# A change to a kernel

A Trainium2 kernel in raw Bass. Each change is traced through the code before it is run; then its result is given, and at the end why.

## The inputs

The reference program's inputs, by name, type and shape:

~~~text
dense_ctx: float32 [2048, 16]
ids: int32 [2048, 40]
tbl_0: float32 [1250, 32]
tbl_1: float32 [1250, 32]
tbl_2: float32 [125000, 32]
tbl_3: float32 [125000, 32]
tbl_4: float32 [125000, 32]
tbl_5: float32 [1250, 32]
tbl_6: float32 [1000, 32]
tbl_7: float32 [125000, 32]
tbl_8: float32 [12500, 32]
tbl_9: float32 [12500, 32]
tbl_10: float32 [1000, 32]
tbl_11: float32 [1250, 32]
tbl_12: float32 [125000, 32]
tbl_13: float32 [1250, 32]
tbl_14: float32 [12500, 32]
tbl_15: float32 [1250, 32]
tbl_16: float32 [12500, 32]
tbl_17: float32 [12500, 32]
tbl_18: float32 [1000, 32]
tbl_19: float32 [1000, 32]
tbl_20: float32 [1250, 32]
tbl_21: float32 [1000, 32]
tbl_22: float32 [125000, 32]
tbl_23: float32 [12500, 32]
tbl_24: float32 [12500, 32]
tbl_25: float32 [1250, 32]
tbl_26: float32 [1250, 32]
tbl_27: float32 [1000, 32]
tbl_28: float32 [1250, 32]
tbl_29: float32 [12500, 32]
tbl_30: float32 [1000, 32]
tbl_31: float32 [1250, 32]
tbl_32: float32 [12500, 32]
tbl_33: float32 [1000, 32]
tbl_34: float32 [1250, 32]
tbl_35: float32 [12500, 32]
tbl_36: float32 [1000, 32]
tbl_37: float32 [12500, 32]
tbl_38: float32 [1250, 32]
tbl_39: float32 [1250, 32]
W_top1: float32 [796, 512]
b_top1: float32 [512]
W_top2: float32 [512, 256]
b_top2: float32 [256]
W_top3: float32 [256, 1]
L0_rec_bilinear_matrices: float32 [780, 32, 32]
~~~

## The kernel

This version passes the check below.

~~~python
from contextlib import ExitStack
import numpy as np
import concourse.bass as bass
from concourse import mybir
P = 128
BATCH = 2048
FIELDS = 40
EMB = 32
DENSE = 16
HID1 = 512
HID2 = 256
CHUNK = 256
BT = CHUNK // P
CHUNKS = BATCH // CHUNK
PER = P // EMB
BLOCKS = FIELDS // PER
SMALL_ROWS = 1000
SMALL = [6, 10, 18, 19, 21, 27, 30, 33]
HOT = len(SMALL) // PER
LARGE = [f for f in range(FIELDS) if f not in SMALL]
ORDER = SMALL + LARGE
GATHERED = BLOCKS - HOT
WAYS = 4
QT = 2
LAST_TARGETS = [1, 2, 3, 0, *range(HOT + 2, BLOCKS)]
GROUPS = [(n, m) for n in range(BLOCKS) for m in (LAST_TARGETS if n + 1 == BLOCKS else range(n + 1))]
NG = len(GROUPS)
FIRST = [n * (n + 1) // 2 for n in range(BLOCKS)]
def members(g):
    n, m = GROUPS[g]
    return range(PER if m < n else PER - 1)
PAIRS = [(PER * n + a, PER * m + s) for g, (n, m) in enumerate(GROUPS) for a in members(g) for s in range(PER)
         if m < n or a < s]
PLACE = {pair: k for k, pair in enumerate(PAIRS)}
WCOLS = (1 + len(PAIRS)) * EMB
PIECE = 30
PIECES = len(PAIRS) // PIECE
RAW = PIECE * EMB
RAW_RING = 8
RAW_LEAD = 3
ZK = 8
ZT = (NG + ZK - 1) // ZK
H1T = HID1 // P
H2T = HID2 // P
ROWS_PER_BLOCK = PER * BT
ROWS_OF_IDS = len(SMALL) * BT
FULL = 16
PROD_RING = 5
BURST = 4
E_RING = 4
E_USES = GATHERED // E_RING
HL_RING = 2
S_RING = 4
S_SLOT = [0, 1, 2, 3, 0, 1, 2, 0, 1, 3]
S_RANK = [S_SLOT[:n].count(S_SLOT[n]) for n in range(BLOCKS)]
S_USES = [S_SLOT.count(slot) for slot in range(S_RING)]
X_SLOTS = BLOCKS + 1
ALU = mybir.AluOpType
ACT = mybir.ActivationFunctionType
F32 = mybir.dt.float32
F32R = mybir.dt.float32r
F16 = mybir.dt.float16
I32 = mybir.dt.int32
assert len(PAIRS) == PIECE * PIECES and NG % 2 and NG % ZK == ZK - 1 and DENSE == 4 * PER and CHUNKS % 2 == 0
def x_slot(n, par):
    return par if n == 0 else n + 1
def tile_end(g, a):
    n, m = GROUPS[g]
    return (PLACE[PER * n + a, PER * m + PER - 1] + 2) * EMB
def pieces_of_tile(g, a):
    return (tile_end(g, a) - EMB - 1) // RAW + 1
SPLIT_START = 8
SPLIT_AFTER = [0] * NG
for g in range(PIECES - SPLIT_START):
    SPLIT_AFTER[2 * g + 1] = 1
SPLIT_BY = [SPLIT_START + sum(SPLIT_AFTER[:g]) for g in range(NG)]
assert all(SPLIT_BY[g] >= pieces_of_tile(g, members(g)[-1]) for g in range(NG))
assert SPLIT_BY[-1] + SPLIT_AFTER[-1] == PIECES
TURN_STEP = {4: 2, 5: 6, 6: 12, 7: 20, 8: 28, 9: 36}
FIRST_TURN_STEP = {3: 2, 4: 6, 5: 10, 6: 18, 7: 22, 8: 30, 9: 36}
NEXT_TURN_STEP = {0: 38, 1: 48, 2: 50, 3: 54}
def turns_at(step, first, last):
    own = [(0, n) for n, at in (FIRST_TURN_STEP if first else TURN_STEP).items() if at == step]
    return own + [(1, n) for n, at in NEXT_TURN_STEP.items() if at == step and not last]
def turns_by(c, step):
    own = FIRST_TURN_STEP if c == 0 else TURN_STEP
    ahead = NEXT_TURN_STEP if c + 1 < CHUNKS else {}
    return c * BLOCKS + BLOCKS - len(own) + sum(at <= step for at in [*own.values(), *ahead.values()])
LOOK_UP_STEP = {14: 0, 15: 1, 22: 2, 23: 3, 39: 4, 40: 5, 43: 6, 44: 7}
BUILD_LEAD = 3
BUILD_AFTER = {step - BUILD_LEAD: f for step, f in LOOK_UP_STEP.items()}
MASK_AFTER = {16: 0, 24: 1, 41: 2, 45: 3}
OH_RING = 2
def pairs_by(c, step):
    return (min(c + 1, CHUNKS - 1) * 2 * HOT) + (sum(at < step for at in LOOK_UP_STEP) // 2 if c + 1 < CHUNKS else 2 * HOT)
def t_slot(c, g):
    return (c * NG + g) % 3 if c + 1 < CHUNKS else 1 + g % 2
def t_free(c, g):
    return c * NG + g - (2 if c + 1 < CHUNKS else 1)
Z_TWICE = 3
def z_place(T, par):
    return T + Z_TWICE * par if T < Z_TWICE else T + Z_TWICE
def keep_step(T):
    return (T + 1) * ZK + 2
MLP_ITEMS = H1T + H2T + 1
MLP_DEPTH = [ZT] * H1T + [H1T] * H2T + [H2T]
MLP_UNITS = [(n, k) for n in range(MLP_ITEMS) for k in range(MLP_DEPTH[n])]
def dealt(units, counts):
    part, given = {step: [] for step in range(NG)}, 0
    for step, count in counts:
        part[step] = units[given:given + count]
        given += len(part[step])
    assert given == len(units)
    return part
MLP_PART = dealt(MLP_UNITS, [*zip(range(ZK - 1, NG, 4), (4, 3, 4, 3, 4, 3, 4, 3, 2, 2, 2, 2)), (NG - 2, H2T)])
LAST_PART = dealt(MLP_UNITS, zip(range(3, 28, 4), MLP_DEPTH))
OWN_FROM = 28
EARLY = [(n, k) for k in range(ZT - 1) for n in range(H1T)]
EARLY_PART = dealt(EARLY, [(step, H1T) for step in range(OWN_FROM + 3, NG, 4)])
assert all(keep_step(k) <= step for step in EARLY_PART for n, k in EARLY_PART[step])
for part in MLP_PART, LAST_PART:
    assert all(n >= H1T or k < Z_TWICE or step < keep_step(k) for step in range(NG) for n, k in part[step])
assert not any(LAST_PART[step] for step in range(OWN_FROM, NG))
def build_tower(nc, t_ids, t_hot_ids, t_hot, tables, t_m, t_w1, t_w2, t_cols, t_dense, t_ident, t_pick, t_spread, t_out, t_qp, t_rows):
    with ExitStack() as ctx:
        def sb(name, shape, dt=F32):
            return ctx.enter_context(nc.sbuf_tensor(name, shape, dt))
        def sem(name):
            return ctx.enter_context(nc.semaphore(name))
        W = sb("W", [P, WCOLS], F32R)
        S = sb("S", [P, S_RING, PER, CHUNK], F32R)
        X = sb("X", [P, X_SLOTS, CHUNK])
        E = sb("E", [P, E_RING, BT, PER * EMB])
        HL = sb("HL", [P, HL_RING, 2, CHUNK], F32R)
        T = sb("T", [P, len(SMALL), QT, 2, P], F32R)
        qp = sb("qp", [P, 2, 2, 2, CHUNK], F16)
        apart = sb("apart", [P, QT, CHUNK], F16)
        oh = sb("oh", [P, OH_RING, QT, CHUNK], F32R)
        picked = sb("picked", [P, PER, CHUNK])
        prod = sb("prod", [P, PROD_RING, PER, CHUNK])
        z = sb("z", [P, ZT + Z_TWICE, CHUNK])
        stage = sb("stage", [P, ZT * HID1 + H1T * HID2])
        cols = sb("cols", [P, H1T + 2 * H2T + 2 * QT + 1])
        dense = sb("dense", [P, CHUNK])
        idx = [sb(f"idx{p}", [P, BT * GATHERED * PER], I32) for p in range(2)]
        ident = sb("ident", [P, P])
        picks = sb("picks", [P, 3 * EMB - PER])
        h1 = sb("h1", [P, H1T, CHUNK])
        h2 = sb("h2", [P, H2T, CHUNK])
        y = sb("y", [1, CHUNK])
        b1, b2, w3 = cols[:, 0:H1T], cols[:, H1T:H1T + H2T], cols[:, H1T + H2T:H1T + 2 * H2T]
        first_col = H1T + 2 * H2T
        q_of, minus_q, way_of = (cols[:, first_col:first_col + QT], cols[:, first_col + QT:first_col + 2 * QT],
                                 cols[:, first_col + 2 * QT:])
        pick, place = picks[:, 0:2 * EMB - PER], picks[:, 2 * EMB - PER:]
        w1 = stage[:, 0:ZT * HID1].rearrange("p (t h) -> p t h", t=ZT)
        w2 = stage[:, ZT * HID1:].rearrange("p (t h) -> p t h", t=H1T)
        half = [slice(s * (P // 2), (s + 1) * (P // 2)) for s in range(2)]
        raw = [stage[half[s % 2], s // 2 * RAW:(s // 2 + 1) * RAW] for s in range(RAW_RING)]
        assert RAW_RING // 2 * RAW <= ZT * HID1 + H1T * HID2
        hot_raw = z[:, 0:len(SMALL), :].rearrange("p f (t w) -> p f t w", t=QT)
        ids_int = h1[:, 0, 0:P].bitcast(I32)
        qp_int = h1[:, 1:3, 0:P].bitcast(I32)
        qp_half = h1[:, 3, 0:P].bitcast(F16).rearrange("p (w b) -> p w b", w=2)
        oh_first = W[:, WCOLS - len(SMALL) * QT * CHUNK:].rearrange("p (f t b) -> p f t b", f=len(SMALL), t=QT)
        first_ways = [qp[:, b, :, :, :].rearrange("p w f b -> p (w f) b") for b in range(HOT)]
        spread = X[0:ROWS_OF_IDS, X_SLOTS - 4:, :].rearrange("p s b -> p (s b)").bitcast(F16).rearrange("p (r b) -> p r b", b=P)
        t_ps = ctx.enter_context(nc.psum_tensor("t_ps", [P, 3, PER, CHUNK], F32))
        side_ps = ctx.enter_context(nc.psum_tensor("side_ps", [P, 2 * CHUNK], F32))
        acc_ps = ctx.enter_context(nc.psum_tensor("acc_ps", [P, 2 * CHUNK], F32))
        turn_ps, z_ps, mlp_ps = side_ps[:, 0:CHUNK], acc_ps[:, 0:CHUNK], acc_ps[:, CHUNK:]
        banks = [side_ps[:, :].rearrange("p (f b) -> p f b", f=2), t_ps[:, 2, 0:2, :]]
        hot_ids_in = sem("hot_ids_in")
        cols_in = sem("cols_in")
        consts_in = sem("consts_in")
        hot_in = [sem(f"hot_in{b}") for b in range(HOT)]
        mlp_in = sem("mlp_in")
        raw_in = [sem(f"raw_in{s}") for s in range(RAW_RING)]
        idx_in = [sem(f"idx_in{p}") for p in range(2)]
        spread_in = sem("spread_in")
        q_spread = sem("q_spread")
        way_spread = sem("way_spread")
        ways_kept = sem("ways_kept")
        qp_in = [sem(f"qp_in{p}") for p in range(2)]
        dense_in = sem("dense_in")
        gathered = [sem(f"gathered{s}") for s in range(E_RING)]
        y_out = sem("y_out")
        y_free = sem("y_free")
        qp_cut = sem("qp_cut")
        qp_made = sem("qp_made")
        qp_out = sem("qp_out")
        hot_heads = sem("hot_heads")
        hot_split = sem("hot_split")
        heads_split = sem("heads_split")
        weights_split = sem("weights_split")
        turned = sem("turned")
        turn_free = sem("turn_free")
        tails = sem("tails")
        rows_out = [sem(f"rows_out{s}") for s in range(HL_RING)]
        s_in = [sem(f"s_in{s}") for s in range(S_RING)]
        apart_done = sem("apart_done")
        oh_built = sem("oh_built")
        oh_used = sem("oh_used")
        masked = sem("masked")
        t_ready = sem("t_ready")
        mul_done = sem("mul_done")
        summed = sem("summed")
        z_kept = sem("z_kept")
        z_last = sem("z_last")
        mlp_ready = sem("mlp_ready")
        mlp_kept = sem("mlp_kept")
        def turn_of(c, n):
            return c * BLOCKS + n
        def mask_of(c, k):
            return c * 2 * HOT + k
        def look_up_of(c, f):
            return c * PER * HOT + f
        block = ctx.enter_context(nc.Block())
        @block.sync
        def _(sp):
            def load_ids(c):
                sp.dma_start(idx[c % 2][:, :], t_ids[c]).then_inc(idx_in[c % 2], FULL)
            def load_top():
                sp.wait_ge(weights_split, PIECES)
                sp.dma_start(w1, t_w1.rearrange("(t p) h -> p t h", p=P)).then_inc(mlp_in, FULL)
                sp.dma_start(w2, t_w2.rearrange("(t p) h -> p t h", p=P)).then_inc(mlp_in, FULL)
            def load_dense(c):
                sp.dma_start(dense[:, :], t_dense[c]).then_inc(dense_in, FULL)
            def load_qp(c, k):
                sp.wait_ge(masked, mask_of(c, k) - 1)
                sp.dma_start(qp[:, k % 2, :, :, :], t_qp[c, k].partition_broadcast(P)).then_inc(qp_in[k % 2], FULL)
            def load_s(c, n):
                slot, ring = S_SLOT[n], n % HL_RING
                sp.wait_ge(tails, turn_of(c, n) + 1)
                sp.dma_start(t_rows[n].rearrange("a d h b -> (a d) (h b)"),
                             HL[:, ring, :, :].rearrange("p h b -> p (h b)").bitcast(F32)).then_inc(rows_out[ring], FULL)
                sp.wait_ge(rows_out[ring], (turn_of(c, n) // HL_RING + 1) * FULL)
                if S_RANK[n]:
                    before = max(m for m in range(n) if S_SLOT[m] == slot)
                    sp.wait_ge(t_ready, c * NG + FIRST[before] + before + 1)
                elif c:
                    before = max(m for m in range(BLOCKS) if S_SLOT[m] == slot)
                    sp.wait_ge(t_ready, (c - 1) * NG + FIRST[before] + before + 1)
                for quadrant in range(P // EMB):
                    sp.dma_start(S[quadrant * EMB:(quadrant + 1) * EMB, slot, :, :].bitcast(F32),
                                 t_rows[n, :, :, quadrant % 2].rearrange("a d b -> d a b")).then_inc(s_in[slot], FULL)
            def store_y(c):
                sp.wait_ge(mlp_kept, (c + 1) * MLP_ITEMS)
                sp.dma_start(t_out[c], y[:, :]).then_inc(y_out, FULL)
            def free_y(c):
                sp.wait_ge(y_out, (c + 1) * FULL)
                sp.sem_inc(y_free, 1)
            sp.dma_start(ids_int, t_hot_ids).then_inc(hot_ids_in, FULL)
            load_ids(0)
            sp.dma_start(spread.rearrange("p r b -> p (r b)"), t_spread).then_inc(spread_in, FULL)
            sp.dma_start(cols[:, :], t_cols).then_inc(cols_in, FULL)
            sp.sem_inc(y_free, 1)
            sp.wait_ge(qp_made, 2)
            for w in range(2):
                sp.dma_start(t_qp[:, :, w].rearrange("c k f (h y) -> (c k) (f h y)", y=P), qp_half[:, w, :]).then_inc(qp_out, FULL)
            sp.dma_start(picks[:, :], t_pick).then_inc(consts_in, FULL)
            sp.dma_start(ident[:, :], t_ident).then_inc(consts_in, FULL)
            for n in range(HOT + 2):
                load_s(0, n)
                if n == 1:
                    load_ids(1)
                    load_dense(0)
            sp.wait_ge(qp_out, 2 * FULL)
            load_qp(1, 0)
            load_qp(1, 1)
            for n in range(HOT + 2, 7):
                load_s(0, n)
            load_qp(1, 2)
            for c in range(CHUNKS):
                last = c + 1 == CHUNKS
                if c > 0:
                    if not last:
                        load_qp(c + 1, 0)
                        load_qp(c + 1, 1)
                    load_s(c, 4)
                    sp.wait_ge(z_last, c)
                    load_dense(c)
                    if c > 1:
                        free_y(c - 2)
                    load_s(c, 5)
                    load_s(c, 6)
                load_s(c, 7)
                if c > 0 and not last:
                    load_qp(c + 1, 2)
                load_s(c, 8)
                if not last:
                    load_qp(c + 1, 3)
                load_s(c, 9)
                if c == 0:
                    load_top()
                if c + 2 < CHUNKS:
                    load_ids(c + 2)
                if not last:
                    for n in range(HOT + 2):
                        load_s(c + 1, n)
                if c > 0:
                    store_y(c - 1)
            free_y(CHUNKS - 2)
            store_y(CHUNKS - 1)
            sp.wait_ge(y_out, CHUNKS * FULL)
        @block.gpsimd
        def _(pool):
            def gather_chunk(c, par, first):
                for e in range(GATHERED):
                    if e >= E_RING:
                        pool.wait_ge(turned, turn_of(c, HOT + e - E_RING) + 1)
                    elif not first:
                        pool.wait_ge(turned, turn_of(c - 1, HOT + e + E_RING) + 1)
                    for bt in range(BT):
                        for s in range(PER):
                            f = e * PER + s
                            pool.indirect_dma_start(
                                out=E[:, e % E_RING, bt, s * EMB:(s + 1) * EMB], out_offset=None,
                                in_=tables[f],
                                in_offset=bass.IndirectOffsetOnAxis(
                                    ap=idx[par][:, bt * GATHERED * PER + f:bt * GATHERED * PER + f + 1], axis=0),
                            ).then_inc(gathered[e % E_RING], FULL)
            for c in range(CHUNKS):
                pool.wait_ge(idx_in[c % 2], (c // 2 + 1) * FULL)
                gather_chunk(c, c % 2, c == 0)
        @block.tensor
        def _(pe):
            def turn(c, n, pairs, first=False):
                pe.wait_ge(masked, pairs)
                if n >= HOT:
                    e = n - HOT
                    pe.wait_ge(gathered[e % E_RING], (c * E_USES + e // E_RING + 1) * ROWS_PER_BLOCK * FULL)
                if not first:
                    pe.wait_ge(turn_free, turn_of(c, n))
                if n < HOT:
                    for s in range(PER):
                        last = pe.matmul(turn_ps[s * EMB:(s + 1) * EMB, 0:CHUNK], place, picked[:, s, :], start=True, stop=True)
                else:
                    for bt in range(BT):
                        last = pe.transpose(turn_ps[:, bt * P:(bt + 1) * P], E[:, e % E_RING, bt, :], ident[:, :])
                last.then_inc(turned, 1)
            def look_up(c, f, turns, first=False):
                k = f // 2
                if f % 2 == 0 and not first:
                    pe.wait_ge(masked, mask_of(c, k))
                elif f % 2 == 0 and k >= len(banks):
                    pe.wait_ge(masked, k - len(banks) + 1)
                if f % 2 == 0 and turns:
                    pe.wait_ge(turn_free, turns)
                pe.wait_ge(oh_built, look_up_of(c, f) + 1)
                bank = banks[k % 2 if first else 0][:, f % 2, :]
                hits = oh_first[:, f, :, :] if first else oh[:, f % OH_RING, :, :]
                terms = [(t, part) for t in range(QT) for part in range(2)]
                for t, part in terms:
                    last = pe.matmul(bank, T[:, f, t, part, :], hits[:, t, :],
                                     start=((t, part) == terms[0]), stop=((t, part) == terms[-1]))
                last.then_inc(oh_used, 1)
            def spread_ids(b, w, done):
                for r in range(b * PER * BT, (b + 1) * PER * BT):
                    f, bt = r // BT % PER, r % BT
                    last = pe.matmul(t_ps[:, w, f, bt * P:(bt + 1) * P], spread[:, r, :], qp_half[0:ROWS_OF_IDS, w, :],
                                     start=True, stop=True)
                last.then_inc(done, 1)
            def transform(c, g, par, first):
                n, m = GROUPS[g]
                if not first or g >= 3:
                    pe.wait_ge(mul_done, t_free(c, g))
                if g == FIRST[n]:
                    slot = S_SLOT[n]
                    pe.wait_ge(s_in[slot], (c * S_USES[slot] + S_RANK[n] + 1) * (P // EMB) * FULL)
                if first:
                    pe.wait_ge(weights_split, pieces_of_tile(g, members(g)[-1]))
                for a in members(g):
                    end = tile_end(g, a)
                    last = pe.matmul(t_ps[:, t_slot(c, g), a, :], W[:, end - P:end], S[:, S_SLOT[n], a, :],
                                     start=True, stop=True)
                last.then_inc(t_ready, 1)
            def sum_pairs(c, g, first):
                Z, k = g // ZK, g % ZK
                pe.wait_ge(mul_done, c * NG + g + 1)
                if k == 0:
                    if Z > 0:
                        pe.wait_ge(z_kept, c * (ZT - 1) + Z)
                    elif not first:
                        pe.wait_ge(z_last, c)
                items = (c - 1) * MLP_ITEMS + (MLP_ITEMS if g + BURST > NG else Z)
                if 0 < items and c + 1 < CHUNKS and (k == 0 or g + BURST > NG):
                    pe.wait_ge(mlp_kept, items)
                for a in members(g):
                    peers = [h for h in range(Z * ZK, min((Z + 1) * ZK, NG)) if a in members(h)]
                    last = pe.matmul(acc_ps[a * EMB:(a + 1) * EMB, 0:CHUNK],
                                     pick[:, EMB - PER - PER * k:2 * EMB - PER - PER * k],
                                     prod[:, g % PROD_RING, a, :], start=(g == peers[0]), stop=(g == peers[-1]), skip_group_check=True)
                last.then_inc(summed, 1)
            def mlp_matmul(done, par, n, k, step):
                last_chunk = done + 1 == CHUNKS
                bank = t_ps[:, 0, 0, :] if last_chunk else mlp_ps
                if not last_chunk:
                    pe.wait_ge(z_kept, done * (ZT - 1) + (step - 1) // ZK)
                if n == 0 and k == 0:
                    pe.wait_ge(mlp_in, 2 * FULL)
                    pe.wait_ge(z_kept, done * (ZT - 1))
                    pe.wait_ge(z_last, done)
                if n > 0 and k == 0:
                    pe.wait_ge(mlp_kept, (done - 1) * MLP_ITEMS + n)
                if n < H1T:
                    out, weights, x = bank, w1[:, k, n * P:(n + 1) * P], z[:, z_place(k, par), :]
                elif n < H1T + H2T:
                    m = n - H1T
                    out, weights, x = bank, w2[:, k, m * P:(m + 1) * P], h1[:, k, :]
                else:
                    out, weights, x = bank[0:1, :], w3[:, k:k + 1], h2[:, k, :]
                last = pe.matmul(out, weights, x, start=(last_chunk and k == 0), stop=(k == MLP_DEPTH[n] - 1), skip_group_check=True)
                if k == MLP_DEPTH[n] - 1:
                    last.then_inc(mlp_ready, 1)
            def own_matmul(n, k):
                if n == 0 and k == 0:
                    pe.wait_ge(mlp_kept, (CHUNKS - 1) * MLP_ITEMS)
                if n % 2 == 0:
                    if k < ZT - 1:
                        pe.wait_ge(z_kept, (CHUNKS - 1) * (ZT - 1) + k + 1)
                    else:
                        pe.wait_ge(z_last, CHUNKS)
                last = pe.matmul(t_ps[:, 0, n, :], w1[:, k, n * P:(n + 1) * P],
                                 z[:, z_place(k, (CHUNKS - 1) % 2), :], start=(k == 0 and n % 2 == 0),
                                 stop=(k == ZT - 1), skip_group_check=True)
                if k == ZT - 1:
                    last.then_inc(mlp_ready, 1)
            def chunk(c, par, first=False, last=False):
                for step in range(NG):
                    for ahead, n in turns_at(step, first, last):
                        turn(c + ahead, n, pairs_by(c, step))
                    if step in LOOK_UP_STEP and not last:
                        look_up(c + 1, LOOK_UP_STEP[step], turns_by(c, step))
                    transform(c, step, par, first)
                    if step == 1 and not first:
                        for g in range(NG // BURST * BURST, NG):
                            sum_pairs(c - 1, g, False)
                    if step % BURST == 1 and step > BURST:
                        for g in range(step - BURST - 1, step - 1):
                            sum_pairs(c, g, first)
                    if not first:
                        for n, k in (LAST_PART if last else MLP_PART)[step]:
                            mlp_matmul(c, 1 - par, n, k, step)
                    if last:
                        for n, k in EARLY_PART[step]:
                            own_matmul(n, k)
                if not first and not last:
                    pe.wait_ge(mlp_kept, c * MLP_ITEMS)
            def last_mlp():
                for g in range(NG // BURST * BURST, NG):
                    sum_pairs(CHUNKS - 1, g, False)
                for n in range(H1T):
                    own_matmul(n, ZT - 1)
                for m in range(H2T):
                    for k in range(H1T):
                        if m == 0:
                            pe.wait_ge(mlp_kept, (CHUNKS - 1) * MLP_ITEMS + k + 1)
                        last = pe.matmul(t_ps[:, 1 + m, 0, :], w2[:, k, m * P:(m + 1) * P], h1[:, k, :],
                                         start=(k == 0), stop=(k == H1T - 1))
                    last.then_inc(mlp_ready, 1)
                for k in range(H2T):
                    pe.wait_ge(mlp_kept, (CHUNKS - 1) * MLP_ITEMS + H1T + k + 1)
                    last = pe.matmul(t_ps[0:1, 1, PER // 2, :], w3[:, k:k + 1], h2[:, k, :],
                                     start=(k == 0), stop=(k == H2T - 1))
                last.then_inc(mlp_ready, 1)
            pe.wait_ge(spread_in, FULL)
            pe.wait_ge(qp_made, 2)
            for b in range(HOT):
                if b > 0:
                    pe.wait_ge(oh_built, b * PER)
                spread_ids(b, 0, q_spread)
                if b > 0:
                    pe.wait_ge(ways_kept, b)
                spread_ids(b, 1, way_spread)
                if b > 0:
                    pe.wait_ge(consts_in, 2 * FULL)
                    turn(0, b - 1, 2 * b, first=True)
                pe.wait_ge(hot_split, b + 1)
                for f in range(b * PER, (b + 1) * PER):
                    look_up(0, f, b, first=True)
            turn(0, HOT - 1, 2 * HOT)
            turn(0, HOT, 2 * HOT)
            chunk(0, 0, first=True)
            for c in range(1, CHUNKS - 1):
                chunk(c, c % 2)
            chunk(CHUNKS - 1, 1, last=True)
            last_mlp()
        @block.scalar
        def _(act):
            def load_piece(n):
                s = n % RAW_RING
                if n >= RAW_RING:
                    act.wait_ge(weights_split, n - RAW_RING + 1)
                act.dma_start(raw[s], t_m[half[s % 2], n * RAW:(n + 1) * RAW]).then_inc(raw_in[s], FULL)
            def load_hot(b):
                fields = slice(b * PER, (b + 1) * PER)
                act.dma_start(hot_raw[:, fields, :, :], t_hot[:, fields, :, :]).then_inc(hot_in[b], FULL)
            def hot_head(b):
                fields = slice(b * PER, (b + 1) * PER)
                act.wait_ge(hot_in[b], FULL)
                nc.scalar.activation(T[:, fields, :, 0, :], hot_raw[:, fields, :, :], ACT.Copy).then_inc(hot_heads, 1)
            def keep_ways(b):
                act.wait_ge(way_spread, b + 1)
                nc.scalar.activation(first_ways[b], t_ps[:, 1, :, :], ACT.Copy).then_inc(ways_kept, 1)
            def split_heads(n):
                s = n % RAW_RING
                if n + RAW_LEAD < PIECES:
                    load_piece(n + RAW_LEAD)
                act.wait_ge(raw_in[s], (n // RAW_RING + 1) * FULL)
                nc.scalar.activation(W[half[s % 2], EMB + n * RAW:EMB + (n + 1) * RAW], raw[s], ACT.Copy).then_inc(heads_split, 1)
            def keep_turned(c, n, par, first=False):
                if c and 0 < n < HOT + 2:
                    act.wait_ge(mul_done, (c - 1) * NG + GROUPS.index((BLOCKS - 1, n)) + 1)
                ring = n % HL_RING
                act.wait_ge(turned, turn_of(c, n) + 1)
                nc.scalar.activation(X[:, x_slot(n, par), :], turn_ps, ACT.Copy)
                if not first:
                    act.wait_ge(rows_out[ring], (c * (BLOCKS // HL_RING) + n // HL_RING) * FULL)
                nc.scalar.activation(HL[:, ring, 0, :], turn_ps, ACT.Copy).then_inc(turn_free, 1)
            def build(c, f):
                if f % 2 == 0:
                    act.wait_ge(qp_in[f // 2 % 2], (2 * (c - 1) + f // 4 + 1) * FULL)
                act.wait_ge(oh_used, look_up_of(c, f) - OH_RING + 1)
                act.wait_ge(oh_built, look_up_of(c, f))
                for t in range(QT):
                    last = nc.scalar.activation(apart[:, t, :], qp[:, f // 2 % 2, 0, f % 2, :], ACT.Abs, bias=minus_q[:, t:t + 1])
                last.then_inc(apart_done, 1)
                act.wait_ge(apart_done, look_up_of(c, f) - len(SMALL) + 1)
                nc.scalar.activation(oh[:, f % OH_RING, :, :], apart[:, :, :], ACT.Relu, bias=1.0, scale=-1.0).then_inc(oh_built, 1)
            def keep_z(c, par, Z):
                act.wait_ge(summed, c * NG + (Z + 1) * ZK)
                nc.scalar.activation(z[:, z_place(Z, par), :], z_ps, ACT.Copy).then_inc(z_kept, 1)
            def keep_mlp(done, n):
                act.wait_ge(mlp_ready, (done - 1) * MLP_ITEMS + n + 1)
                bank = t_ps[:, 0, 0, :] if done + 1 == CHUNKS else mlp_ps
                if n < H1T:
                    out = nc.scalar.activation(h1[:, n, :], bank, ACT.Relu, bias=b1[:, n:n + 1])
                elif n < H1T + H2T:
                    m = n - H1T
                    out = nc.scalar.activation(h2[:, m, :], bank, ACT.Relu, bias=b2[:, m:m + 1])
                else:
                    act.wait_ge(y_free, done)
                    out = nc.scalar.activation(y[:, :], bank[0:1, :], ACT.Copy)
                out.then_inc(mlp_kept, 1)
            def keep_last_mlp():
                base = (CHUNKS - 1) * MLP_ITEMS
                for n in range(H1T):
                    act.wait_ge(mlp_ready, base + n // 2 * 2 + 2)
                    nc.scalar.activation(h1[:, n, :], t_ps[:, 0, n, :], ACT.Relu, bias=b1[:, n:n + 1]).then_inc(mlp_kept, 1)
                for m in range(H2T):
                    act.wait_ge(mlp_ready, base + H1T + m + 1)
                    nc.scalar.activation(h2[:, m, :], t_ps[:, 1 + m, 0, :], ACT.Relu, bias=b2[:, m:m + 1]).then_inc(mlp_kept, 1)
                act.wait_ge(mlp_ready, base + MLP_ITEMS)
                act.wait_ge(y_free, CHUNKS)
                nc.scalar.activation(y[:, :], t_ps[0:1, 1, PER // 2, :], ACT.Copy).then_inc(mlp_kept, 1)
            def chunk(c, par, first=False, last=False):
                for step in range(NG):
                    for Z in range(ZT - 1):
                        if keep_step(Z) == step:
                            keep_z(c, par, Z)
                    for ahead, n in turns_at(step, first, last):
                        keep_turned(c + ahead, n, (par + ahead) % 2)
                    if not first:
                        for n, k in (LAST_PART if last else MLP_PART)[step]:
                            if k == MLP_DEPTH[n] - 1:
                                keep_mlp(c, n)
                    if step in BUILD_AFTER and not last:
                        build(c + 1, BUILD_AFTER[step])
                    if first:
                        for n in range(SPLIT_BY[step], SPLIT_BY[step] + SPLIT_AFTER[step]):
                            split_heads(n)
            load_hot(0)
            load_piece(0)
            load_hot(1)
            for n in range(1, RAW_LEAD):
                load_piece(n)
            hot_head(0)
            keep_ways(0)
            split_heads(0)
            hot_head(1)
            keep_ways(1)
            act.wait_ge(cols_in, FULL)
            for n in range(1, 4):
                split_heads(n)
            keep_turned(0, 0, 0, first=True)
            for n in range(4, 6):
                split_heads(n)
            keep_turned(0, 1, 0, first=True)
            for n in range(6, SPLIT_START):
                split_heads(n)
            keep_turned(0, HOT, 0)
            chunk(0, 0, first=True)
            for c in range(1, CHUNKS - 1):
                chunk(c, c % 2)
            chunk(CHUNKS - 1, 1, last=True)
            keep_last_mlp()
        @block.vector
        def _(dve):
            def split_tails(n):
                part = slice(EMB + n * RAW, EMB + (n + 1) * RAW)
                dve.wait_ge(heads_split, n + 1)
                nc.vector.tensor_tensor(W[half[1 - n % 2], part], raw[n % RAW_RING], W[half[n % 2], part].bitcast(F32),
                                        ALU.subtract).then_inc(weights_split, 1)
            def take_tails(c, n, par):
                dve.wait_ge(turn_free, turn_of(c, n) + 1)
                nc.vector.tensor_tensor(HL[:, n % HL_RING, 1, :], X[:, x_slot(n, par), :], HL[:, n % HL_RING, 0, :].bitcast(F32),
                                        ALU.subtract).then_inc(tails, 1)
            def build_first(f):
                dve.wait_ge(q_spread, f // PER + 1)
                for t in range(QT):
                    last = nc.vector.tensor_scalar(oh_first[:, f, t, :], t_ps[:, 0, f % PER, :], q_of[:, t:t + 1], None, ALU.is_equal)
                last.then_inc(oh_built, 1)
            def mask(c, k, first=False):
                dve.wait_ge(oh_used, look_up_of(c, 2 * k + 2))
                pair = slice(k % 2 * 2, k % 2 * 2 + 2)
                if first:
                    dve.wait_ge(ways_kept, k // 2 + 1)
                    ways, bank = first_ways[k // 2][:, pair, :], banks[k % 2]
                else:
                    ways, bank = qp[:, k % 2, 1, :, :], banks[0]
                nc.vector.scalar_tensor_tensor(picked[:, pair, :], ways, way_of, bank, ALU.is_equal, ALU.mult).then_inc(masked, 1)
            def hot_tail(b):
                fields = slice(b * PER, (b + 1) * PER)
                dve.wait_ge(hot_heads, b + 1)
                nc.vector.tensor_tensor(T[:, fields, :, 1, :], hot_raw[:, fields, :, :], T[:, fields, :, 0, :].bitcast(F32),
                                        ALU.subtract).then_inc(hot_split, 1)
            def multiply(c, g, par, first):
                n, m = GROUPS[g]
                dve.wait_ge(t_ready, c * NG + g + 1)
                if g >= PROD_RING or not first:
                    dve.wait_ge(summed, c * NG + g - PROD_RING + 1)
                size = len(members(g))
                nc.vector.tensor_tensor(prod[:, g % PROD_RING, 0:size, :], t_ps[:, t_slot(c, g), 0:size, :],
                                        X[:, x_slot(m, par), :].unsqueeze(1).broadcast_to([P, size, CHUNK]),
                                        ALU.mult).then_inc(mul_done, 1)
            def last_z(c, par):
                dve.wait_ge(summed, (c + 1) * NG)
                dve.wait_ge(dense_in, (c + 1) * FULL)
                nc.vector.tensor_tensor(z[:, z_place(ZT - 1, par), :], z_ps, dense[:, :],
                                        ALU.add).then_inc(z_last, 1)
            def chunk(c, par, first=False, last=False):
                for g in range(NG):
                    for ahead, n in turns_at(g, first, last):
                        take_tails(c + ahead, n, (par + ahead) % 2)
                    multiply(c, g, par, first)
                    if g == 2 and not first:
                        last_z(c - 1, 1 - par)
                    if g in MASK_AFTER and not last:
                        mask(c + 1, MASK_AFTER[g])
                    if first:
                        for n in range(SPLIT_BY[g], SPLIT_BY[g] + SPLIT_AFTER[g]):
                            split_tails(n)
            dve.wait_ge(hot_ids_in, FULL)
            nc.vector.tensor_scalar(qp_int[:, 0, :], ids_int, WAYS.bit_length() - 1, None, ALU.logical_shift_right).then_inc(qp_cut, 1)
            nc.vector.tensor_scalar(qp_int[:, 1, :], ids_int, WAYS - 1, None, ALU.bitwise_and).then_inc(qp_cut, 1)
            dve.wait_ge(qp_cut, 2)
            nc.vector.tensor_copy(qp_half[:, :, :], qp_int[:, :, :]).then_inc(qp_made, 2)
            nc.vector.memset(W[:, 0:EMB].bitcast(F32), 0.0)
            dve.wait_ge(cols_in, FULL)
            for f in range(2):
                build_first(f)
            hot_tail(0)
            for f in range(2, PER):
                build_first(f)
            split_tails(0)
            mask(0, 0, first=True)
            mask(0, 1, first=True)
            for f in range(PER, 2 * PER):
                build_first(f)
            hot_tail(1)
            for n in range(1, 3):
                split_tails(n)
            take_tails(0, 0, 0)
            mask(0, 2, first=True)
            mask(0, 3, first=True)
            for n in range(3, 5):
                split_tails(n)
            take_tails(0, 1, 0)
            for n in range(5, SPLIT_START):
                split_tails(n)
            take_tails(0, HOT, 0)
            chunk(0, 0, first=True)
            for c in range(1, CHUNKS - 1):
                chunk(c, c % 2)
            chunk(CHUNKS - 1, 1, last=True)
            last_z(CHUNKS - 1, (CHUNKS - 1) % 2)
def pair_index(i, j):
    return i * FIELDS - i * (i + 1) // 2 + j - i - 1
def laid_out(inputs):
    ids = np.asarray(inputs["ids"])
    gathered_ids = ids[:, LARGE].reshape(CHUNKS, BT, P, len(LARGE)).transpose(0, 2, 1, 3)
    arrays = {"ids": np.ascontiguousarray(gathered_ids.reshape(CHUNKS, P, BT * len(LARGE)))}
    arrays["hot_ids"] = np.ascontiguousarray(
        ids[:, SMALL].reshape(CHUNKS, BT, P, 2 * HOT, 2).transpose(0, 3, 4, 1, 2).reshape(P, P))
    hot = np.zeros((P, len(SMALL), QT, P), np.float32)
    for k, f in enumerate(SMALL):
        table = np.asarray(inputs[f"tbl_{f}"])
        rows = np.zeros((QT * P * WAYS, EMB), table.dtype)
        rows[:SMALL_ROWS] = table
        hot[:, k] = rows.reshape(QT, P, WAYS * EMB).transpose(1, 0, 2)
    arrays["hot"] = hot
    for f in LARGE:
        arrays[f"tbl_{f}"] = np.ascontiguousarray(inputs[f"tbl_{f}"])
    M = np.asarray(inputs["L0_rec_bilinear_matrices"])
    W1 = np.asarray(inputs["W_top1"])
    pairs = FIELDS * (FIELDS - 1) // 2
    def matrix(source, target):
        i, j = ORDER[source], ORDER[target]
        return M[pair_index(i, j)] if i < j else M[pair_index(j, i)].T
    m = np.stack([matrix(source, target) for source, target in PAIRS], axis=1)
    w1 = np.zeros((ZT * P, HID1), W1.dtype)
    for g, (n, b) in enumerate(GROUPS):
        for a in members(g):
            for s in range(PER):
                if b < n or a < s:
                    i, j = sorted((ORDER[PER * n + a], ORDER[PER * b + s]))
                    w1[g // ZK * P + EMB * a + PER * (g % ZK) + s] = W1[pair_index(i, j)]
    x = np.asarray(inputs["dense_ctx"])
    dense = np.zeros((CHUNKS, P, CHUNK), x.dtype)
    for r in range(DENSE):
        row = EMB * (r // PER) + PER * (NG % ZK) + r % PER
        w1[(ZT - 1) * P + row] = W1[pairs + r]
        dense[:, row, :] = x[:, r].reshape(CHUNKS, CHUNK)
    arrays["m"] = np.concatenate([m.reshape(EMB, len(PAIRS) * EMB)] * PER)
    arrays["w1"] = w1
    arrays["dense"] = dense
    arrays["w2"] = np.ascontiguousarray(inputs["W_top2"])
    lanes = np.arange(P, dtype=np.float32)[:, None]
    arrays["cols"] = np.concatenate(
        [np.concatenate([np.asarray(inputs[key]).reshape(-1, P) for key in ("b_top1", "b_top2", "W_top3")]).T]
        + [lanes + P * t for t in range(QT)] + [-lanes - P * t for t in range(QT)] + [lanes // EMB], axis=1)
    arrays["ident"] = np.eye(P, dtype=np.float32)
    picks = np.zeros((P, 3 * EMB - PER), np.float32)
    for r in range(P):
        picks[r, EMB - PER + r // EMB] = 1
        picks[r, 2 * EMB - PER + r % EMB] = 1
    arrays["picks"] = picks
    arrays["spread"] = np.repeat(np.eye(ROWS_OF_IDS, dtype=np.float16), P, axis=1)
    return arrays
def kernel(**inputs):
    import concourse.bacc as bacc
    from concourse.bass_utils import run_bass_kernel_spmd
    nc = bacc.Bacc("TRN2", target_bir_lowering=False, num_devices=1, dynamic_dma_scratch_size=4096)
    arrays = laid_out(inputs)
    ap = {name: nc.dram_tensor(f"in_{name}", a.shape, mybir.dt.from_np(a.dtype), kind="ExternalInput").ap()
          for name, a in arrays.items()}
    out = nc.dram_tensor("out_y", (CHUNKS, 1, CHUNK), F32, kind="ExternalOutput").ap()
    qp = nc.dram_tensor("qp_rows", (CHUNKS, 2 * HOT, 2, 2, CHUNK), F16, kind="Internal").ap()
    rows = nc.dram_tensor("s_rows", (BLOCKS, PER, EMB, 2, CHUNK), F32, kind="Internal").ap()
    build_tower(nc, ap["ids"], ap["hot_ids"], ap["hot"], [ap[f"tbl_{f}"] for f in LARGE], ap["m"], ap["w1"], ap["w2"],
                ap["cols"], ap["dense"], ap["ident"], ap["picks"], ap["spread"], out, qp, rows)
    result = run_bass_kernel_spmd(nc, [{f"in_{name}": a for name, a in arrays.items()}], core_ids=[0])
    return np.asarray(result.results[0]["out_y"]).reshape(BATCH, 1)
~~~

## The check

Each version is built for the chip and then run in the instruction-level simulator with its race detector on. The run must end, and the outputs must be finite and agree with the reference within bounds. A version can fail by a data race, a semaphore race, a deadlock, NaN or inf, wrong values, a read of memory that it has not written, or a refusal by the build. The simulator fills memory that was never written with NaN and refuses most reads of bytes that still belong to an earlier tile. The race detector takes semaphore waits and drains, with what follows from them, as order. Queue order serves between TensorE's matmuls and transposes, except in the row-tile case below; on another engine it does not order a compute instruction's write after an earlier compute instruction's read, whatever the distance. It also counts as data races, when nothing orders them, two engines on one PSUM bank and 32-partition quadrant, reads included; two matmuls from different row tiles of one tiling mode into one bank and quadrant; and two Pool instructions in which different Q7 cores both read or both write the same 16 partitions, the cores being counted from each operand's start partition. A wait on an engine's compute instruction covers its earlier compute instructions. Most reads of SBUF or PSUM bytes last written under another tensor's name are refused, padding included.

## Change 1, to the kernel above

~~~diff
--- before.py
+++ after.py
@@ -112,7 +112,7 @@
         given += len(part[step])
     assert given == len(units)
     return part
-MLP_PART = dealt(MLP_UNITS, [*zip(range(ZK - 1, NG, 4), (4, 3, 4, 3, 4, 3, 4, 3, 2, 2, 2, 2)), (NG - 2, H2T)])
+MLP_PART = dealt(MLP_UNITS, zip(range(BURST + 1, NG, BURST), (4, 3, 4, 3, 4, 3, 4, 3, 2, 2, 2, 2, H2T)))
 LAST_PART = dealt(MLP_UNITS, zip(range(3, 28, 4), MLP_DEPTH))
 OWN_FROM = 28
 EARLY = [(n, k) for k in range(ZT - 1) for n in range(H1T)]
@@ -396,7 +396,7 @@
                 last_chunk = done + 1 == CHUNKS
                 bank = t_ps[:, 0, 0, :] if last_chunk else mlp_ps
                 if not last_chunk:
-                    pe.wait_ge(z_kept, done * (ZT - 1) + (step - 1) // ZK)
+                    pe.wait_ge(z_kept, done * (ZT - 1) + (step - 2) // ZK)
                 if n == 0 and k == 0:
                     pe.wait_ge(mlp_in, 2 * FULL)
                     pe.wait_ge(z_kept, done * (ZT - 1))
@@ -436,11 +436,15 @@
                     if step == 1 and not first:
                         for g in range(NG // BURST * BURST, NG):
                             sum_pairs(c - 1, g, False)
+                    part = [] if first else (LAST_PART if last else MLP_PART)[step]
+                    if step % ZK == 1:
+                        for n, k in part:
+                            mlp_matmul(c, 1 - par, n, k, step)
                     if step % BURST == 1 and step > BURST:
                         for g in range(step - BURST - 1, step - 1):
                             sum_pairs(c, g, first)
-                    if not first:
-                        for n, k in (LAST_PART if last else MLP_PART)[step]:
+                    if step % ZK != 1:
+                        for n, k in part:
                             mlp_matmul(c, 1 - par, n, k, step)
                     if last:
                         for n, k in EARLY_PART[step]:
@@ -534,6 +538,8 @@
             def keep_mlp(done, n):
                 act.wait_ge(mlp_ready, (done - 1) * MLP_ITEMS + n + 1)
                 bank = t_ps[:, 0, 0, :] if done + 1 == CHUNKS else mlp_ps
+                if done + 1 < CHUNKS and n + 1 < MLP_ITEMS:
+                    act.wait_ge(summed, done * NG + (n + 1) * ZK)
                 if n < H1T:
                     out = nc.scalar.activation(h1[:, n, :], bank, ACT.Relu, bias=b1[:, n:n + 1])
                 elif n < H1T + H2T:
~~~

### Trace

1. The diff, hunk by hunk.
 - `MLP_PART` now deals at `range(BURST + 1, NG, BURST)`, ending with count H2T. This decides when `w1`/`w2`/`w3`, `z`, `h1`, `h2` are read and when `mlp_ps` is written.
 - `mlp_matmul` waits on `z_kept` with `(step - 2) // ZK`.
 - PE `chunk` runs the MLP part before the sums when `step % ZK == 1`, otherwise after.
 - `keep_mlp` gains a wait on `summed >= done*NG + (n+1)*ZK` for items 0 to 5 outside the last chunk.

2. Dealing. NG=55, ZK=8, ZT=7, MLP_ITEMS=7, depths [7,7,7,7,4,4,2], 38 units. The steps are 5,9,...,53, thirteen of them. The counts 4,3,4,3,4,3,4,3,2,2,2,2,2 add to 38, so `assert given == len(units)` holds. Item 0 has steps 5 and 9; item 1, 13 and 17; item 2, 21 and 25; item 3, 29 and 33; item 4, 37 and 41; item 5, 45 and 49; item 6, 53.

3. The import assert on `z`: k>=3 of items 0 to 3 must come before keep_step(k) = 34, 42, 50, 58. The latest units are item 3: k=3 at 29, k=4..6 at 33. 33 < 34, so it holds, by one step.

4. Is one step enough at run time? `keep_z(c, par, 3)` writes z slot 6 after `summed >= c*55+32`, which is group 31, summed at PE step 33. Since 33 % 8 = 1, the MLP units of step 33 are issued before that sum. The Trainium skill's TensorE page says matmuls complete in program order, so the wait on `summed` covers those reads. Slots for T<3 alternate by `par`; the MLP uses 1-par.

5. Written bits. Non-last MLP matmuls never use start (`start=(last_chunk and k == 0)`), and `acc_ps` is one bank shared by z columns 0:256 and MLP columns 256:512. The skill's PSUM page says a starting matmul clears the bits of the whole bank in its quadrants. So each item needs a clear before k=0 and none within it. Sums at step s cover groups s-5..s-2, so starts for groups 0,8,...,48 fall at steps 5,13,21,29,37,45,53.

6. At 5, 13, ..., 53 the remainder by 8 is 5, so the MLP part follows the start sums. Item 0 takes its four units after the clear at step 5 and three at step 9; the next clear is at 13. Item 3: clear at 29, units at 29 and 33, next clear at 37. Item 6: clear at 53, both units after it. No item straddles a clear.

7. Are all four quadrants cleared? Group 0 is diagonal, so `members(0)` is a=0..2, and quadrant 3 starts at group 1. Step 5 sums groups 0..3 before its MLP units, so quadrant 3 is cleared too. Groups 8,16,24,32,40,48 are not diagonal (diagonals are 0,2,5,9,14,20,27,35,44,54), so they start all four.

8. Bank conflict: item 0 becomes ready in step 9, but PE goes on to write z_ps with groups 4..7 in that bank. Does ACT read `mlp_ps` meanwhile? The new `act.wait_ge(summed, done * NG + (n + 1) * ZK)` gives c*55+8, met by group 7, the last write of that burst. The next acc write is group 8 at step 13, k==0, which waits for `z_kept >= c*6+1` and `mlp_kept >= (c-1)*7+1`. Both ACT reads are closed on both sides. Item 5: `summed` 48 through step 49, next write group 48 at step 53 waiting for items (c-1)*7+6.

9. Item 6 has no `summed` wait. Its matmuls come after sums 48..51 in step 53, and `mlp_ready` covers those. PE's next acc writes are groups 52..54 in the next chunk, behind `pe.wait_ge(mlp_kept, c * MLP_ITEMS)` at the chunk's end. `last_z` on DVE waits for those sums, so it is ordered after ACT's read as well.

10. The changed `z_kept` quotient gives 0,0,1,1,2,2,3,3,4,4,5,5,6 over the steps. Would the old value have been needed at step 9? There the units precede sums 4..7, so `keep_z(0)` cannot have started: it needs `summed` 8. Value 0 is right; value 1 would ask for something PE itself has yet to feed. At step 17 the value 1 was already met at group 8. The DVE read by `last_z(c-1)` precedes step 5, because group 0 waits for `z_last >= c`.

11. Deadlock: ACT now blocks in steps 9,17,25,33,41,49 until PE finishes the same step's sums. What does PE need from ACT by then? S blocks: step 17 needs block 5, kept at step 6; step 25 block 6, at 12; step 33 block 7, at 20; step 41 block 8, at 28; step 49 block 9, at 36. Step 9 needs block 3, kept in the preceding chunk. All are ahead of the block in ACT's stream.

12. Lookups: 14,15 use builds at 11,12; 22,23 at 19,20; 39,40 at 36,37; 43,44 at 40,41. The build at 41 follows `keep_mlp(4)`, which needs PE only through step 41. Turn 48 needs masks finished at DVE 45 and the earlier turn kept at 38. DVE needs at most multiply 47 for `summed` 48. SP's `load_qp(c+1, 3)`, ahead of block 9, needs mask 1 at DVE step 24. No cycle appears.

13. Data of the later layers. Item 4's first matmul waits for `mlp_kept >= (done-1)*7+4`, covering all h1; item 6 waits for +6, covering h2. Overwriting h1[0] in the next chunk follows that chunk's `mlp_ready`, behind all earlier PE reads. Item 0 at step 5 waits for `mlp_in`, all `z_kept` and `z_last`. In chunk 1 `load_top` needs only weight splits from chunk 0 and precedes `load_s(1, n)`.

14. First and last chunks. First: `part = []`. Last: LAST_PART steps 3,7,...,27 are never 1 mod 8, so their place is unchanged; `keep_mlp` skips the new wait as done+1 equals CHUNKS; the bank there is `t_ps[:, 0, 0, :]`. EARLY_PART is untouched. `summed` is incremented only by PE, in order, so the new wait has one possible meeting increment.

15. Weighing. No operand or buffer is new. The riskiest new access is ACT's read of `mlp_ps` after an item that ends before the burst's z sums. It is closed before by the new `summed` wait and after by the k==0 waits on `mlp_kept` and `z_kept`. The bit clears stay outside items, and the waits form no cycle. The forecast is a pass.

Verdict before the run: it passes the check (chance of passing: 93 in 100).

### Result

The version passed the check. It also gave the right result on a Trainium2 chip.

## Why change 1 passed

A near version failed with a data race:

~~~text
PsumBankConflict: PSUM bank conflict (core 0): Activation READ(acc_ps) and the earlier PE WRITE(acc_ps) both use PSUM bank 7, partitions 0-31, and nothing orders them: the earlier instruction is PE instruction #621 and engine Activation is only synchronized with PE instructions through #613.
Prior Instruction I-3327 :  PE Matmult wait:S[mul_done]>=62 out=[dt.float32@acc_ps_set:[[512, 32], [1, 256]]] in=[dt.float32@prod_set+1024:[[5120, 128], [1, 256]], dt.float32@picks_set+4:[[92, 128], [1, 32]]] start_tensor_calc=False stop_tensor_calc=False tile_size=(128, 32) tile_position=(0, 0) 
[cut]
~~~

From that version to this one:

~~~diff
--- before.py
+++ after.py
@@ -539,4 +539,6 @@
                 act.wait_ge(mlp_ready, (done - 1) * MLP_ITEMS + n + 1)
                 bank = t_ps[:, 0, 0, :] if done + 1 == CHUNKS else mlp_ps
+                if done + 1 < CHUNKS and n + 1 < MLP_ITEMS:
+                    act.wait_ge(summed, done * NG + (n + 1) * ZK)
                 if n < H1T:
                     out = nc.scalar.activation(h1[:, n, :], bank, ACT.Relu, bias=b1[:, n:n + 1])
~~~

The easiest place to break is bank 7, which `z_ps` and `mlp_ps` share through `acc_ps`. In steps 9, 17, ..., 49, PE ends an item and then writes the next four groups' sums into that bank. `mlp_ready` covers PE only through the item's last matmul.

The near version lacked only `act.wait_ge(summed, done * NG + (n + 1) * ZK)`. Its message fits step 9 of chunk 1: `mul_done>=62` is 55+6+1, so group 6; `prod_set+1024` is ring slot 1, `picks_set+4` is k=6, and partitions 0-31 are a=0. If #613 is item 0's last matmul, groups 4 and 5 add 4 and 3 matmuls, and group 6's first is #621. The reader is likely `keep_mlp(1, 0)`.

With the line, ACT waits for `summed` 63, given by group 7. The next write, group 8, waits for `mlp_kept` and `z_kept`. Item 6 needs no such line: it follows groups 48 to 51, and `pe.wait_ge(mlp_kept, c * MLP_ITEMS)` holds back group 52.

The deciding rule, two engines on one bank and quadrant, is in the message and on the Trainium skill's PSUM page. The written bits also hold, since each item fits between two clears.

The trace in hindsight. The forecast was right. Step 8 decided it: it named the step 9 overlap, the `summed` wait that closes it before the read, and the `mlp_kept` and `z_kept` waits after it. The near version's message shows that overlap. Steps 5 to 7 close the accumulation risk, and step 9 rightly explains item 6's exemption. The recounts of 38 units over thirteen steps and of quotients 0,0,1,1,...,5,5,6 agree. The pass settles the cycle doubts of steps 11 and 12 for the simulator, and the chip run gave right values. Step 10's point that the old quotient would ask at step 9 for a `z_kept` PE has not yet fed follows from the code but is not run. Step 3 is false on its margin: only k=3 is bound by `keep_step(3)` = 34, and its last read is at step 29, so it holds by five steps; the units at step 33 are k=4..6, bound by 42, 50 and 58. Step 4 takes over that one step: the last read of z slot 6 is at step 29, not 33, so its order is safe with more room than the step says.

To carry over. When matmuls are moved ahead of other writes to the same PSUM bank, check that the reader on another engine waits for the last of those later writes, and that the next write waits for the read. When accumulation without a start flag shares that bank, also check that no bank clear falls inside a group.
